# A change to a kernel

A Trainium2 kernel in Tile for eight cores. Each change is traced through the code before it is run; then its result is given, and at the end why.

## The inputs

From the reference program:

~~~python
kernel_name = 'mk_seq_preln_d1_jaxref_r8_c1e600'
_drawn_inputs = setup_float32
def setup_float32(seed: int=0):
    np.random.seed(seed)
    _w = jnp.asarray
    def _L0_attn_setup():
        import jax, jax.numpy as jnp
        import numpy as np
        import math
        N_HEADS = 16
        def _rope_tables(seq_len, head_dim):
            pos = jnp.arange(seq_len, dtype=jnp.float32)
            freqs = jnp.exp(jnp.arange(0, head_dim, 2, dtype=jnp.float32) * (-math.log(10000.0) / head_dim))
            angles = pos[:, None] * freqs[None, :]
            cos_emb = jnp.zeros((seq_len, head_dim), jnp.float32).at[:, 0::2].set(jnp.cos(angles))
            sin_emb = jnp.zeros((seq_len, head_dim), jnp.float32).at[:, 1::2].set(jnp.sin(angles))
            return (cos_emb, sin_emb)
        key = jax.random.key(0)
        ks = jax.random.split(key, 5)
        B, S, D = (2, 256, 128)
        scale = 1.0 / math.sqrt(D)
        return {'x': jax.random.normal(ks[0], (B, S, D), jnp.float32), 'Wq': jax.random.normal(ks[1], (D, D), jnp.float32) * scale, 'Wk': jax.random.normal(ks[2], (D, D), jnp.float32) * scale, 'Wv': jax.random.normal(ks[3], (D, D), jnp.float32) * scale, 'Wo': jax.random.normal(ks[4], (D, D), jnp.float32) * scale}
    _L0_attn_in = _L0_attn_setup()
    def _L0_ffn_setup():
        import jax, jax.numpy as jnp
        import numpy as np
        B, S, H, F, E = (4, 256, 128, 512, 8)
        key = jax.random.key(0)
        ks = jax.random.split(key, 8)
        s = 1.0 / np.sqrt(H)
        sf = 1.0 / np.sqrt(F)
        return {'x': jax.random.normal(ks[0], (B, S, H), jnp.float32), 'wr': jax.random.uniform(ks[1], (H, E), jnp.float32, -s, s), 'br': jax.random.uniform(ks[2], (E,), jnp.float32, -s, s), 'w1': jax.random.uniform(ks[3], (E, H, F), jnp.float32, -s, s), 'b1': jax.random.uniform(ks[4], (E, F), jnp.float32, -s, s), 'w2': jax.random.uniform(ks[5], (E, F, H), jnp.float32, -sf, sf), 'b2': jax.random.uniform(ks[6], (E, H), jnp.float32, -sf, sf)}
    _L0_ffn_in = _L0_ffn_setup()
    _d = {'L0_attn_x': _L0_attn_in['x'], 'L0_attn_Wq': _L0_attn_in['Wq'], 'L0_attn_Wk': _L0_attn_in['Wk'], 'L0_attn_Wv': _L0_attn_in['Wv'], 'L0_attn_Wo': _L0_attn_in['Wo'], 'L0_ffn_wr': _L0_ffn_in['wr'], 'L0_ffn_br': _L0_ffn_in['br'], 'L0_ffn_w1': _L0_ffn_in['w1'], 'L0_ffn_b1': _L0_ffn_in['b1'], 'L0_ffn_w2': _L0_ffn_in['w2'], 'L0_ffn_b2': _L0_ffn_in['b2']}
    _x0 = _d['L0_attn_x']
    _d['L0_attn_x'] = jax.random.normal(jax.random.fold_in(jax.random.key(0), 1), (4, 1024, 128), dtype=_x0.dtype)
    del _x0
    return _d
def setup_float32(seed=0):
    import zlib
    import numpy as np
    out = dict(_drawn_inputs(seed))
    spreads = {}
    factors = {'L0_ffn_b1': 3.119}
    for name, (base, spread) in spreads.items():
        noise = np.random.default_rng([zlib.crc32(name.encode()), seed]).standard_normal(out[name].shape)
        drawn = base * np.exp(spread * noise) if base else spread * noise
        out[name] = jnp.asarray(drawn.astype(out[name].dtype))
    for name, factor in factors.items():
        out[name] = (out[name] * factor).astype(out[name].dtype)
    return out
def setup_inputs():
    return {k: jnp.asarray(v).astype(jnp.bfloat16) for k, v in setup_float32(0).items()}
~~~

## The kernel

This version passes the check below.

~~~python
import math
import ml_dtypes
import numpy as np
import concourse.bass as bass
from concourse import mybir
DT = mybir.dt
A = mybir.AluOpType
AF = mybir.ActivationFunctionType
AX = mybir.AxisListType.X
ENG = mybir.EngineType
BF, F32, F16 = DT.bfloat16, DT.float32, DT.float16
S, D, H, HD, E, F = 1024, 128, 16, 8, 8, 512
EPS = 1e-5
NT = 4
P = "L0_attn_"
G = "L0_ffn_"
def input_shard_spec():
    return {P + "x": (("core_a", "core_b"), None, None)}
def _tables():
    pos = np.arange(S, dtype=np.float64)
    fr = np.exp(np.arange(0, HD, 2, dtype=np.float64) * (-math.log(10000.0) / HD))
    ang = pos[:, None] * fr[None, :]
    t = np.zeros((2, 128, 512), np.float64)
    for half in range(2):
        for q in range(NT):
            tok = half * 512 + np.arange(128) * NT + q
            cols = q * 128 + np.arange(128)
            for j in range(4):
                for i in range(4):
                    t[half, 32 * j + 2 * i, cols] = np.cos(ang[tok, i])
                    t[half, 32 * j + 2 * i + 1, cols] = -np.sin(ang[tok, i])
                t[half, 32 * j + 8, cols] = 1.0
    sel = np.zeros((128, 512), np.float32)
    for h in range(H):
        g, j = divmod(h, 4)
        for r in range(8):
            sel[h * 8 + 2 * (r // 2), g * 128 + 32 * j + r] = 1.0
    ident = np.eye(128, dtype=np.float32)
    cb = np.concatenate([sel, ident], 1).astype(ml_dtypes.bfloat16)
    bcol = np.zeros((128, 1), np.float32)
    for j in range(4):
        bcol[32 * j + 8] = 1.0
    iota = np.tile(np.arange(8, dtype=np.float32)[None], (128, 1))
    cf = np.concatenate([bcol, iota], 1).astype(np.float32)
    return t.astype(np.float16), cb, cf
def kernel(tc, ins, outs):
    nc = tc.nc
    tab_np, cb_np, cf_np = _tables()
    tab_d = nc.inline_tensor(tab_np, name="rope_tab")
    cb_d = nc.inline_tensor(cb_np, name="const_bf")
    cf_d = nc.inline_tensor(cf_np, name="const_f32")
    x_d = ins[P + "x"]
    out = outs[0]
    V = nc.vector
    kp = tc.sbuf_pool(name="keep", bufs=1)
    wp = tc.sbuf_pool(name="work", bufs=2)
    ep = tc.sbuf_pool(name="pexp", bufs=5)
    ppv = tc.psum_pool(name="ppv", bufs=1)
    pms = tc.psum_pool(name="pms", bufs=1)
    with kp as kp, wp as wp, ep as ep, ppv as ppv, pms as pms:
        with tc.manual_schedule(engines={ENG.PE, ENG.Activation, ENG.DVE, ENG.SP}):
            _body(tc, nc, ins, out, x_d, tab_d, cb_d, cf_d, kp, wp, ep, ppv, pms)
def _body(tc, nc, ins, out, x_d, tab_d, cb_d, cf_d, kp, wp, ep, ppv, pms):
    V, T, ACT, PL = nc.vector, nc.tensor, nc.scalar, nc.gpsimd
    psc_cm = tc.psum_pool(name="psc", bufs=2)
    psc = psc_cm.__enter__()
    def view(ap, shape, dt):
        ap = ap[: shape[0], :]
        if dt == BF:
            ap = ap.bitcast(BF)
        ap = ap[:, : int(np.prod(shape[1:]))]
        if len(shape) == 3:
            ap = ap.rearrange("p (a b) -> p a b", b=shape[2])
        return ap
    def ms(shape, dt=F32):
        return view(pms.tile([128, 512], F32, name="ms")[:], shape, dt)
    half = nc.sync.partition_id() % 2
    hs = [half, 1 - half]
    xo = [kp.tile([128, 4, 128], BF, name=f"xo{s}") for s in range(2)]
    tab = [kp.tile([128, 512], F16, name=f"tab{s}") for s in range(2)]
    cb = kp.tile([128, 640], BF, name="cb")
    cf = kp.tile([128, 9], F32, name="cf")
    wq = kp.tile([128, 128], BF, name="wq")
    wk = kp.tile([128, 128], BF, name="wk")
    wv = kp.tile([128, 128], BF, name="wv")
    wo_ = kp.tile([128, 128], BF, name="wo_")
    w1 = kp.tile([128, E, F], BF, name="w1")
    w2 = [kp.tile([128, E, 128], BF, name=f"w2_{c}") for c in range(4)]
    wr = kp.tile([128, E], BF, name="wr")
    br = kp.tile([1, E], BF, name="br")
    b1 = kp.tile([E, F], BF, name="b1")
    b2 = kp.tile([E, 128], BF, name="b2")
    xr = x_d[0].rearrange("(h p q) d -> h p q d", h=2, q=NT)
    sel, ident = cb[:, 0:512], cb[:, 512:640]
    bcol, iota8 = cf[:, 0:1], cf[:, 1:9]
    ACT.dma_start(out=wq[:], in_=ins[P + "Wq"][:, :])
    ACT.dma_start(out=cb[:], in_=cb_d[:, :])
    SP = nc.sync
    SP.dma_start(out=xo[0][:], in_=xr[bass.ds(hs[0], 1)].squeeze(0))
    SP.dma_start(out=wk[:], in_=ins[P + "Wk"][:, :])
    SP.dma_start(out=xo[1][:], in_=xr[bass.ds(hs[1], 1)].squeeze(0))
    SP.dma_start(out=tab[0][:], in_=tab_d[bass.ds(hs[0], 1)].squeeze(0))
    SP.dma_start(out=cf[:], in_=cf_d[:, :])
    SP.dma_start(out=wv[:], in_=ins[P + "Wv"][:, :])
    SP.dma_start(out=tab[1][:], in_=tab_d[bass.ds(hs[1], 1)].squeeze(0))
    SP.dma_start(out=wo_[:], in_=ins[P + "Wo"][:, :])
    SP.dma_start(out=wr[:], in_=ins[G + "wr"][:, :])
    SP.dma_start(out=br[:], in_=ins[G + "br"][:].unsqueeze(0))
    SP.dma_start(out=b1[:], in_=ins[G + "b1"][:, :])
    SP.dma_start(out=b2[:], in_=ins[G + "b2"][:, :])
    SP.dma_start(out=w1[:], in_=ins[G + "w1"][:, :, :].rearrange("e h f -> h e f"))
    w2r = ins[G + "w2"][:, :, :].rearrange("e (c f) h -> c f e h", c=4)
    for c in range(4):
        SP.dma_start(out=w2[c][:], in_=w2r[c])
    epsc = kp.tile([128, 1], F32, name="epsc")
    PL.memset(epsc[:], EPS)
    scr = kp.tile([128, 1], F32, name="scr")
    vsp = [kp.tile([128, 4, H, 9], BF, name=f"vsp{s}") for s in range(2)]
    PL.memset(vsp[0][:], 1.0)
    mhalf = kp.tile([128, 4], F32, name="mhalf")
    PL.memset(mhalf[:], -0.5)
    ones_b = kp.tile([1, 128], BF, name="ones_b")
    PL.memset(ones_b[:], 1.0)
    PL.memset(vsp[1][:], 1.0)
    xnT = [kp.tile([128, 4, 128], BF, name=f"xnT{s}") for s in range(2)]
    ksp = [[kp.tile([128, 512], BF, name=f"ksp{g}{s}") for s in range(2)] for g in range(4)]
    q0 = [kp.tile([128, 128], BF, name=f"q0{g}") for g in range(4)]
    qsp = [None] + [kp.tile([128, 4, 128], BF, name=f"qsp{b}") for b in range(1, 4)]
    wtq = kp.tile([128, 512], BF, name="wtq")
    wtk = kp.tile([128, 512], BF, name="wtk")
    wvT = kp.tile([128, 128], BF, name="wvT")
    woT = kp.tile([128, 128], BF, name="woT")
    ACT.activation(scr[:], epsc[:], AF.Sqrt)
    pw = psc.tile([128, 3, 512], F32, name="sc")
    T.matmul(pw[:, 0, :], lhsT=wq[:], rhs=sel, start=True, stop=True)
    ACT.activation(wtq[:], pw[:, 0, :], AF.Copy)
    pj = psc.tile([128, 3, 512], F32, name="sc")
    T.matmul(pj[:, 0, :], lhsT=wk[:], rhs=sel, start=True, stop=True)
    pre = ppv.tile([128, 512], F32, name="pv")
    def spin0(n, cols):
        for _ in range(n):
            T.matmul(pre[:, 0:cols], lhsT=ident, rhs=sel[:, 0:cols], start=True, stop=True)
    spin0(4, 512)
    class LN:
        pass
    ln = []
    for s in range(2):
        o = LN()
        o.st = kp.tile([128, 4, 6], F32, name=f"st{s}")
        o.m2, o.d2, o.v2, o.rs, o.ve = (kp.tile([128, 4], F32, name=f"{n}{s}") for n in ("m2", "d2", "v2", "rs", "ve"))
        o.xn = [kp.tile([128, 128], BF, name=f"xn{s}{q}") for q in range(4)]
        ln.append(o)
    def bnst(s):
        for q in range(4):
            V.bn_stats(ln[s].st[:, q, :], xo[s][:, q, :])
    def var(s):
        o = ln[s]
        V.tensor_tensor(o.d2[:], o.st[:, :, 1], o.st[:, :, 4], A.subtract)
        V.tensor_tensor(o.v2[:], o.st[:, :, 2], o.st[:, :, 5], A.add)
        V.tensor_tensor(o.d2[:], o.d2[:], o.d2[:], A.mult)
        V.scalar_tensor_tensor(o.v2[:], o.d2[:], 32.0, o.v2[:], A.mult, A.add)
    def mean(s):
        o = ln[s]
        V.tensor_tensor(o.m2[:], o.st[:, :, 1], o.st[:, :, 4], A.add)
        V.tensor_scalar(o.m2[:], o.m2[:], 0.5, None, A.mult)
    def norm(s, q):
        o = ln[s]
        V.tensor_scalar(o.xn[q][:], xo[s][:, q, :], o.m2[:, q : q + 1], o.rs[:, q : q + 1], A.subtract, A.mult)
    bnst(0)
    var(0)
    mean(0)
    ACT.activation(ln[0].ve[:], ln[0].v2[:], AF.Sqrt, scale=1.0 / 128, bias=epsc[:])
    ACT.activation(wtk[:], pj[:, 0, :], AF.Copy)
    ACT.activation(scr[:], epsc[:], AF.Exp)
    def bn1(q):
        V.bn_stats(ln[1].st[:, q, :], xo[1][:, q, :])
    bn1(0)
    V.reciprocal(ln[0].rs[:], ln[0].ve[:])
    pt = ms([128, 4, 128], BF)
    for q in range(4):
        norm(0, q)
        T.transpose(pt[:, q, :], ln[0].xn[q][:], ident)
        spin0(1 if q < 3 else 5, 128)
    bn1(1)
    bn1(2)
    bn1(3)
    V.tensor_copy(xnT[0][:], pt)
    var(1)
    V.tensor_scalar(ln[1].ve[:], ln[1].v2[:], 1.0 / 128, EPS, A.mult, A.add)
    PL.tensor_tensor(ln[1].rs[:], ln[1].ve[:], mhalf[:], A.pow)
    mean(1)
    def kproj(g, s, dst):
        T.matmul(
            dst,
            lhsT=wtk[:, g * 128 : g * 128 + 128],
            rhs=xnT[s][:].rearrange("p q t -> p (q t)"),
            start=True,
            stop=True,
        )
        V.scalar_tensor_tensor(ksp[g][s][:], dst, bcol, tab[s][:], A.add, A.mult)
    def qmm(b, g, dst):
        T.matmul(dst, lhsT=wtq[:, g * 128 : g * 128 + 128], rhs=xnT[0][:, b, :], start=True, stop=True)
    def qblock(b):
        dst = ms([128, 4, 128])
        for g in range(4):
            qmm(b, g, dst[:, g, :])
        V.tensor_tensor(
            qsp[b][:], dst, tab[0][:, b * 128 : b * 128 + 128].unsqueeze(1).to_broadcast([128, 4, 128]), A.mult
        )
    def vproj(s):
        pp = ms([128, 4, 128])
        for q in range(4):
            T.matmul(pp[:, q, :], lhsT=xnT[s][:, q, :], rhs=wvT[:], start=True, stop=True)
        V.tensor_copy(vsp[s][:, :, :, 0:8], pp.rearrange("p q (h r) -> p q h r", r=8))
    def q0rope(g):
        V.tensor_tensor(q0[g][:], pj[:, 2, g * 128 : g * 128 + 128], tab[0][:, 0:128], A.mult)
    def full_ppv():
        return ppv.tile([128, 512], F32, name="pv")
    qmm(0, 0, pj[:, 1, 0:128])
    V.tensor_tensor(q0[0][:], pj[:, 1, 0:128], tab[0][:, 0:128], A.mult)
    kproj(0, 0, pw[:, 0, :])
    for g in range(1, 4):
        qmm(0, g, pj[:, 2, g * 128 : g * 128 + 128])
    q0rope(1)
    kproj(1, 0, full_ppv()[:])
    T.matmul(pj[:, 0, 0:128], lhsT=wv[:], rhs=ident, start=True, stop=True)
    ACT.activation(wvT[:], pj[:, 0, 0:128], AF.Copy)
    for g in range(2, 4):
        q0rope(g)
    def start1():
        for q in range(4):
            norm(1, q)
        kproj(2, 0, ms([128, 512]))
    def start2():
        pt = view(full_ppv()[:], [128, 4, 128], BF)
        for q in range(4):
            T.transpose(pt[:, q, :], ln[1].xn[q][:], ident)
        vproj(0)
        V.tensor_copy(xnT[1][:], pt)
    def wo_t():
        pp = ms([128, 128])
        T.matmul(pp, lhsT=wo_[:], rhs=ident, start=True, stop=True)
        V.tensor_copy(woT[:], pp)
    def qb(b):
        return lambda: qblock(b)
    def kp_(g, s):
        return lambda: kproj(g, s, ms([128, 512]))
    chain = [
        ("M", 0, 1 if f is wo_t else 4, f)
        for f in (
            start1, start2, kp_(3, 0), kp_(0, 1), kp_(1, 1), lambda: vproj(1),
            kp_(2, 1), kp_(3, 1), qb(1), wo_t, qb(2), qb(3),
        )
    ]
    pvt = {}
    ctxq = [kp.tile([128, 128], BF, name=f"ctxq{b}") for b in range(4)]
    def qk(grp, warm=0):
        sc = psc.tile([128, 3, 512], F32, name="sc")
        for _ in range(warm):
            T.matmul(sc[:, 2, :], lhsT=ident, rhs=sel, start=True, stop=True)
        for a in range(4):
            for u, (b, g, m, j) in enumerate(grp):
                q = q0[g][32 * j : 32 * j + 32, :] if b == 0 else qsp[b][32 * j : 32 * j + 32, g, :]
                T.matmul(
                    sc[:, u, a * 128 : a * 128 + 128],
                    lhsT=ksp[g][m][32 * j : 32 * j + 32, a * 128 : a * 128 + 128],
                    rhs=q,
                    start=True,
                    stop=True,
                )
        n = len(grp)
        pe = ep.tile([128, 3, 512], BF, name="pe")
        ACT.activation(pe[:, :n, :], sc[:, :n, :], AF.Exp, scale=1.0 / math.sqrt(HD))
        return pe
    def normctx(b, h0, h1):
        n = h1 - h0
        rc = wp.tile([128, n, 1], F32, name="rc")
        V.reciprocal(rc[:], pvt[b][0][:, h0:h1, 8:9])
        V.tensor_tensor(
            ctxq[b][:, h0 * 8 : h1 * 8].rearrange("p (j r) -> p j r", r=8),
            pvt[b][0][:, h0:h1, 0:8],
            rc[:].to_broadcast([128, n, 8]),
            A.mult,
        )
    def two_runs(full, c0):
        step = 144 - c0
        return full[:, c0 : c0 + 2 * step].rearrange("p (a c) -> p a c", a=2)[:, :, 0:9]
    def pv(unit, pe, u):
        b, g, m, j = unit
        h = 4 * g + j
        first = b not in pvt
        if first:
            full = ppv.tile([128, 512], F32, name="pv")
            pvt[b] = full[:, 0:144].rearrange("p (h r) -> p h r", r=9), full
        for a in range(4):
            T.matmul(
                two_runs(pvt[b][1], 9 * h),
                lhsT=pe[:, u, a * 128 : a * 128 + 128],
                rhs=vsp[m][:, a, h, :].unsqueeze(1).to_broadcast([128, 2, 9]),
                start=first and a == 0,
                stop=m == 1 and a == 3,
                skip_group_check=True,
            )
    x1s = [kp.tile([128, 128], F32, name=f"x1_{b}") for b in range(4)]
    ohs = [kp.tile([128, E], F32, name=f"oh_{b}") for b in range(4)]
    ohTs = [kp.tile([E, 128], BF, name=f"ohT_{b}") for b in range(4)]
    hst = [kp.tile([128, 4, 128], F32, name=f"hst_{b}") for b in range(3)]
    hT = [[kp.tile([128, 2, 128], BF, name=f"hT_{b}{c}") for c in range(2)] for b in range(4)]
    ob = [kp.tile([128, n, 128], BF, name=f"ob{n}{i}") for i, n in enumerate((2, 1, 1))]
    env = {}
    def ctx_t(b, pt):
        T.matmul(pt, lhsT=ctxq[b][:], rhs=ident, start=True, stop=True)
        cT = wp.tile([128, 128], BF, name="cT")
        V.tensor_copy(cT[:], pt)
        env["cT", b] = cT
    def wo(b, py):
        T.matmul(py, lhsT=env["cT", b][:], rhs=woT[:], start=True, stop=True)
        x1 = x1s[b]
        V.tensor_tensor(x1[:], py, xo[0][:, b, :], A.add)
        st2 = wp.tile([128, 6], F32, name="st2")
        mv = wp.tile([128, 2], F32, name="mv")
        V.bn_stats(st2[:], x1[:])
        V.bn_aggr(mv[:], st2[:])
        ve = wp.tile([128, 1], F32, name="ve")
        V.tensor_scalar(ve[:], mv[:, 1:2], EPS, None, A.add)
        r2 = wp.tile([128, 1], F32, name="r2")
        PL.tensor_tensor(r2[:], ve[:], mhalf[:, 0:1], A.pow)
        env["ln", b] = mv, r2
    def ln_post(b):
        mv, r2 = env["ln", b]
        xn2 = wp.tile([128, 128], F32, name="xn2")
        V.tensor_scalar(xn2[:], x1s[b][:], mv[:, 0:1], r2[:], A.subtract, A.mult)
        hi = wp.tile([128, 128], BF, name="hi")
        V.tensor_copy(hi[:], xn2[:])
        lo = wp.tile([128, 128], BF, name="lo")
        V.tensor_tensor(lo[:], xn2[:], hi[:], A.subtract)
        env["hl", b] = hi, lo
    def x_t(b, px, st):
        for i in range(2):
            T.matmul(px[:, i, :], lhsT=env["hl", b][i][:], rhs=ident, start=st, stop=True, skip_group_check=True)
        xT = wp.tile([128, 2, 128], BF, name="xT")
        V.tensor_copy(xT[:], px)
        env["xT", b] = xT
    def router(b, pr, st):
        xT = env["xT", b]
        T.matmul(pr, lhsT=xT[:, 0, :], rhs=wr[:], start=st, stop=False, skip_group_check=True)
        T.matmul(pr, lhsT=xT[:, 1, :], rhs=wr[:], start=False, stop=False, skip_group_check=True)
        T.matmul(pr, lhsT=ones_b[:], rhs=br[:], start=False, stop=True, skip_group_check=True)
        m8 = wp.tile([128, 8], F32, name="m8")
        i8 = wp.tile([128, 8], DT.uint32, name="i8")
        lg = wp.tile([128, E], F32, name="lg")
        V.tensor_copy(lg[:], pr)
        V.max(m8[:], lg[:])
        V.max_index(i8[:], m8[:], lg[:])
        oh = wp.tile([128, E], BF, name="oh")
        V.tensor_scalar(oh[:], iota8, i8[:, 0:1], None, A.is_equal)
        PL.tensor_copy(ohs[b][:], oh[:])
        env["oh", b] = oh
    def oh_t(b, po):
        T.matmul(po, lhsT=env["oh", b][:], rhs=ident, start=True, stop=True)
        V.tensor_copy(ohTs[b][:], po)
    def xm_alloc(b):
        env["xm", b] = [wp.tile([128, 4, 128], BF, name=f"xm{i}") for i in range(2)]
        return env["xm", b]
    def xm_mul(b, i, mask):
        V.tensor_tensor(
            env["xm", b][i][:], mask, env["xT", b][:, 0, :].unsqueeze(1).to_broadcast([128, 4, 128]), A.mult
        )
    def f1mm(b, fc, e, dst):
        if e < E:
            T.matmul(
                dst,
                lhsT=w1[:, e, fc * 128 : fc * 128 + 128],
                rhs=env["xm", b][e // 4][:, e % 4, :],
                start=e == 0,
                stop=False,
            )
        else:
            T.matmul(dst, lhsT=b1[:, fc * 128 : fc * 128 + 128], rhs=ohTs[b][:], start=False, stop=True)
    def masks(b, pm):
        oh = env["oh", b]
        for e in range(E):
            T.transpose(pm[:, e, :], oh[:, e : e + 1].to_broadcast([128, 128]), ident)
        xm_alloc(b)
        for i in range(2):
            xm_mul(b, i, pm[:, 4 * i : 4 * i + 4, :])
    f1 = []
    free = [True]
    def f1_push(b):
        def part(c2, lo, hi):
            def go():
                if lo == 0:
                    env["ph"] = ms([128, 2, 128])
                for k in range(lo, hi):
                    f1mm(b, 2 * c2 + k // 9, k % 9, env["ph"][:, k // 9, :])
                if hi == 18:
                    V.tensor_copy(hst[b][:, 2 * c2 : 2 * c2 + 2, :], env["ph"])
            return go
        for c2 in range(2):
            f1.extend([(k == 2, part(c2, 6 * k, 6 * k + 6)) for k in range(3)])
    def spin(n):
        cur = pvt[max(pvt)][1] if pvt else None
        for _ in range(n):
            if cur is not None:
                T.matmul(
                    cur[:, 144:248], lhsT=ident, rhs=sel[:, 0:104], start=False, stop=False, skip_group_check=True
                )
    def masks_f1(b):
        masks(b, ms([128, 8, 128], BF))
    def oh_f1(b):
        oh_t(b, ms([E, 128]))
        f1_push(b)
    def ffn_chain(b):
        def reg(c0, c1):
            return pvt[b + 1][1][:, c0:c1]
        return [
            ("M", 1, 1, lambda: ctx_t(b, ms([128, 128]))),
            ("M", 1, 1, lambda: wo(b, ms([128, 128]))),
            ("N", 1, 0, lambda: ln_post(b)),
            ("P", 1, 2, lambda: x_t(b, reg(256, 512).rearrange("p (a t) -> p a t", a=2), False)),
            ("P", 1, 0, lambda: router(b, reg(248, 256), False)),
            ("M", 2, 8, lambda: masks_f1(b)),
            ("M", 1, 1, lambda: oh_f1(b)),
        ]
    units = []
    for b in range(4):
        if b == 0:
            order = [(g, m) for m in range(2) for g in range(4)]
        else:
            order = [(g, m) for g in range(4) for m in range(2)]
        units += [(b, g, m, j) for g, m in order for j in range(4)]
    groups = [units[i : i + 3] for i in range(0, len(units), 3)]
    tick = [0]
    def choose():
        tick[0] += 1
        did, n, fns = False, 0, []
        if chain:
            kind, delay, cost, fn = chain[0]
            if tick[0] >= env.get("last", 0) + delay and (kind != "M" or free[0]):
                chain.pop(0)
                fns.append(fn)
                env["last"] = tick[0]
                did = kind == "M"
                n = cost * 128
        if not did and f1:
            free[0], fn = f1.pop(0)
            fns.insert(0, fn)
            n += 683
        return n, fns
    def fill(want=880):
        n, fns = choose()
        spin(-(-(want - n) // 104))
        for fn in fns:
            fn()
    pes = [qk(groups[0])]
    fill()
    pes.append(qk(groups[1], 3))
    fill()
    todo = []
    for i, grp in enumerate(groups):
        if i + 2 < len(groups):
            pes.append(qk(groups[i + 2], 2 if i < 2 else 0))
        todo += [(unit, pes[i], u) for u, unit in enumerate(grp)]
        done = None
        while todo and done is None:
            unit, pe, u = todo.pop(0)
            pv(unit, pe, u)
            if unit[1:] == (3, 1, 3):
                done = unit[0]
        n, fns = choose()
        if i + 2 < len(groups):
            spin(-(-(880 - n) // 104))
        if done is not None:
            normctx(done, 0, 16)
            if done < 3:
                chain += ffn_chain(done)
                env["last"] = tick[0]
        for fn in fns:
            fn()
    print("left", len(f1), len(chain))
    while chain:
        fill(0)
    psc_cm.__exit__(None, None, None)
    with tc.psum_pool(name="pt", bufs=4) as ptl, tc.psum_pool(name="pch", bufs=2) as pch:
        _tail(locals())
def _tail(L):
    class O:
        pass
    o = O()
    o.__dict__.update(L)
    tc, nc, V, T, ACT, PL, SP = o.tc, o.nc, o.V, o.T, o.ACT, o.PL, o.SP
    env, kp, wp, ptl, hT, hst, ohTs, ohs, x1s, ob, w2, b2, ident = (
        o.env, o.kp, o.wp, o.ptl, o.hT, o.hst, o.ohTs, o.ohs, o.x1s, o.ob, o.w2, o.b2, o.ident
    )
    ms = o.ms
    def bank():
        return ptl.tile([128, 512], F32, name="t")[:]
    def cbank(shape, dt=F32):
        return o.view(o.pch.tile([128, 512], F32, name="c")[:], shape, dt)
    def gelu(b, c2, src):
        ACT.activation(hT[b][c2][:], src, AF.Gelu)
    for b in range(2):
        for c2 in range(2):
            gelu(b, c2, hst[b][:, 2 * c2 : 2 * c2 + 2, :])
    def ffn1(b):
        for c2 in range(2):
            ph = cbank([128, 2, 128])
            for c in range(2):
                for e in range(9):
                    o.f1mm(b, 2 * c2 + c, e, ph[:, c, :])
                    if e in (2, 5, 8):
                        yield
            gelu(b, c2, ph)
    pfs = {}
    def select(b, eh):
        pr = wp.tile([128, 4, 128], BF, name=f"prod{eh}")
        pfv = pfs[b][eh].rearrange("p (e h) -> p e h", e=4)
        if eh == 0:
            for e in range(4):
                ACT.activation(pr[:, e, :], pfv[:, e, :], AF.Copy, scale=ohs[b][:, e : e + 1])
        else:
            V.tensor_tensor(pr[:], pfv, ohs[b][:, 4:8].unsqueeze(2).to_broadcast([128, 4, 128]), A.mult)
        env["prod", b, eh] = pr
    def mm2(b):
        pfs[b] = [bank() for _ in range(2)]
        order = [(eh, c) for eh in range(2) for c in range(4)]
        if b == 3:
            order = [(0, 0), (0, 1), (1, 0), (1, 1), (0, 2), (0, 3), (1, 2), (1, 3)]
        for eh, c in order:
            T.matmul(
                pfs[b][eh],
                lhsT=hT[b][c // 2][:, c % 2, :],
                rhs=w2[c][:, 4 * eh : 4 * eh + 4, :].rearrange("p e h -> p (e h)"),
                start=c == 0,
                stop=c == 3,
            )
            if c == 3:
                select(b, eh)
            yield
    def acc2(b):
        po = o.ppv.tile([128, 512], F32, name="pv")[:, 0:128]
        prod = [env["prod", b, eh] for eh in range(2)]
        T.matmul(po, lhsT=ohTs[b][:], rhs=b2[:], start=True, stop=False)
        if b < 3:
            V.tensor_tensor(prod[0][:], prod[0][:], prod[1][:], A.add)
            prod = prod[:1]
        n = 4 * len(prod)
        for e in range(n):
            T.matmul(po, lhsT=ident, rhs=prod[e // 4][:, e % 4, :], start=False, stop=e == n - 1)
        V.tensor_tensor(ob[max(b - 1, 0)][:, b if b < 2 else 0, :], po, x1s[b][:], A.add)
        yield
    def bg():
        while o.f1:
            o.f1.pop(0)[1]()
            yield
        for c2 in range(2):
            gelu(2, c2, hst[2][:, 2 * c2 : 2 * c2 + 2, :])
        yield from mm2(0)
        yield from mm2(1)
        yield from acc2(0)
        yield from mm2(2)
        yield from acc2(1)
    w = bg()
    def more(n):
        for _ in range(n):
            next(w, None)
    more(2)
    o.ctx_t(3, cbank([128, 128]))
    more(2)
    o.wo(3, cbank([128, 128]))
    more(9)
    o.ln_post(3)
    more(1)
    o.x_t(3, cbank([128, 2, 128]), True)
    more(2)
    o.router(3, cbank([128, 8]), True)
    more(4)
    o.masks(3, ms([128, 8, 128], BF))
    more(3)
    o.oh_t(3, cbank([E, 128]))
    for _ in ffn1(3):
        pass
    more(100)
    dst = o.out[:, :, :].flatten().rearrange("(r p q) -> p r q", r=8, p=128)
    ev = [kp.tile([128, 8, n * 128], BF, name=f"ev{i}") for i, n in enumerate((2, 1, 1))]
    def exchange(i):
        n = (2, 1, 1)[i] * 128
        c0 = (0, 256, 384)[i]
        src = ob[i][:].rearrange("p t d -> p (t d)")
        with tc.collective(replica_groups=[list(range(8))], shared_outs=[ev[i][:]], sems=1) as cc:
            (recv,) = cc.sems
            inc = cc.remote_dma_broadcast_einops(ev[i][:], src, remote_sem=recv, repeat="R p f -> S p R f")
            cc.wait_inc(recv, inc if isinstance(inc, int) else 16, acquire=[ev[i][:]])
        SP.dma_start(out=dst[:, :, c0 : c0 + n], in_=ev[i][:])
    exchange(0)
    m3 = mm2(3)
    for _ in range(4):
        next(m3)
    for _ in acc2(2):
        pass
    exchange(1)
    for _ in m3:
        pass
    for _ in acc2(3):
        pass
    exchange(2)
~~~

## The check

Each version is built for the chip and then run in the instruction-level simulator with its race detector on. The run must end, and the outputs must be finite and agree with the reference within bounds. A version can fail by a data race, a semaphore race, a deadlock, NaN or inf, wrong values, a read of memory that it has not written, or a refusal by the build. The simulator fills memory that was never written with NaN and refuses most reads of bytes that still belong to an earlier tile. Tile gives a tile its slot at its first write; tiles of one tag take their slots in the order in which the code first writes them, while other ready work may be reordered; a deadlock over slots is found when the kernel is built. The race detector takes semaphore waits and drains, with what follows from them, as order. Queue order serves between TensorE's matmuls and transposes, except in the row-tile case below; on another engine it does not order a compute instruction's write after an earlier compute instruction's read, whatever the distance. It also counts as data races, when nothing orders them, two engines on one PSUM bank and 32-partition quadrant, reads included; two matmuls from different row tiles of one tiling mode into one bank and quadrant; and two Pool instructions in which different Q7 cores both read or both write the same 16 partitions, the cores being counted from each operand's start partition. A wait on an engine's compute instruction covers its earlier compute instructions. Most reads of SBUF or PSUM bytes last written under another tensor's name are refused, padding included.

## Change 1, to the kernel above

~~~diff
--- before.py
+++ after.py
@@ -9,6 +9,7 @@
 AX = mybir.AxisListType.X
 ENG = mybir.EngineType
 BF, F32, F16 = DT.bfloat16, DT.float32, DT.float16
+LIMIT = 60.0
 S, D, H, HD, E, F = 1024, 128, 16, 8, 8, 512
 EPS = 1e-5
 NT = 4
@@ -245,16 +246,96 @@
         return lambda: qblock(b)
     def kp_(g, s):
         return lambda: kproj(g, s, ms([128, 512]))
+    wtg = kp.tile([128, 2, 64], BF, name="wtg")
+    def guard(s):
+        if s == 0:
+            for i, w in enumerate((wtq, wtk)):
+                PL.tensor_copy(
+                    wtg[:, i, :].rearrange("p (h r) -> p h r", r=4),
+                    w[:].rearrange("p (h r) -> p h r", r=32)[:, :, 0:8:2],
+                )
+        dst = ms([128, 512])
+        T.matmul(
+            dst,
+            lhsT=wtg[:].rearrange("p a b -> p (a b)"),
+            rhs=xnT[s][:].rearrange("p q t -> p (q t)"),
+            start=True,
+            stop=True,
+        )
+        V.tensor_reduce(gmax[:, s : s + 1], dst, axis=AX, op=A.max, apply_absolute_value=True)
+    def flag():
+        gm = kp.tile([128, 1], BF, name="gm")
+        gr = kp.tile([1, 128], F32, name="gr")
+        gp = kp.tile([1, 64], F32, name="gp")
+        gb = kp.tile([1, 16], F32, name="gb")
+        g1 = kp.tile([1, 1], F32, name="g1")
+        V.tensor_tensor(gm[:], gmax[:, 0:1], gmax[:, 1:2], A.max)
+        row = ms([1, 128])
+        T.matmul(row, lhsT=gm[:], rhs=ident, start=True, stop=True)
+        V.tensor_copy(gr[:], row)
+        V.tensor_tensor(gp[:], gr[:, 0:64], gr[:, 64:128], A.mult)
+        V.reduce_sum(gb[:], gp[:].rearrange("p (h r) -> p h r", r=4), axis=AX)
+        V.reduce_max(g1[:], gb[:], axis=AX)
+        V.tensor_scalar(unsafe[:], g1[:], LIMIT * math.sqrt(HD), None, A.is_gt)
+    def slow(nlast):
+        nm = len(groups) - nlast
+        V.memset(spread[:], 0.0)
+        for b in range(4):
+            for g in range(4):
+                qa = q0[g][:] if b == 0 else qsp[b][:, g, :]
+                for j in range(4):
+                    r = slice(32 * j, 32 * j + 32)
+                    sc = psc.tile([128, 3, 512], F32, name="sc")
+                    for m in range(2):
+                        T.matmul(sc[:, m, :], lhsT=qa[r, :], rhs=ksp[g][m][r, :], start=True, stop=True)
+                    mx = wp.tile([128, 1], F32, name="mx")
+                    V.reduce_max(mx[:], sc[:, 0:2, :].rearrange("p a b -> p (a b)"), axis=AX)
+                    c = g * 128 + 32 * j + 8
+                    V.tensor_scalar(spread[:, c : c + 1], mx[:], -1.0, None, A.mult)
+                pm = ms([128, 128])
+                T.matmul(pm, lhsT=spread[:, g * 128 : g * 128 + 128], rhs=ident, start=True, stop=True)
+                V.tensor_tensor(qa, qa, pm, A.add)
+        bank = pvt[3]
+        for b in range(4):
+            pvt[b] = bank
+        seen = set()
+        redo = [list(l) for l in f1_done]
+        for i in range(nm):
+            pe = qk(groups[i], pe=pslow[i % 2])
+            for u, unit in enumerate(groups[i]):
+                b = unit[0]
+                pv(unit, pe, u, first=b not in seen)
+                seen.add(b)
+                if unit[1:] == (3, 1, 3):
+                    normctx(b, 0, 16)
+                    steps = [
+                        lambda: ctx_t(b, ms([128, 128])),
+                        lambda: wo(b, ms([128, 128])),
+                        lambda: ln_post(b),
+                        lambda: x_t(b, ms([128, 2, 128]), True),
+                        lambda: router(b, ms([128, E]), True),
+                        lambda: masks(b, ms([128, 8, 128], BF)),
+                        lambda: oh_t(b, ms([E, 128])),
+                    ]
+                    for fn in steps[: len(steps) - (len(chain) if b == 2 else 0)] + redo[b]:
+                        fn()
+        for i in range(nm, len(groups)):
+            qk(groups[i], pe=pes[i])
     chain = [
         ("M", 0, 1 if f is wo_t else 4, f)
         for f in (
             start1, start2, kp_(3, 0), kp_(0, 1), kp_(1, 1), lambda: vproj(1),
             kp_(2, 1), kp_(3, 1), qb(1), wo_t, qb(2), qb(3),
+            lambda: guard(0), lambda: guard(1), flag,
         )
     ]
+    gmax = kp.tile([128, 2], F32, name="gmax")
+    unsafe = kp.tile([1, 1], DT.int32, name="unsafe")
+    spread = kp.tile([128, 512], BF, name="spread")
+    pslow = [kp.tile([128, 3, 512], BF, name=f"pslow{i}") for i in range(2)]
     pvt = {}
     ctxq = [kp.tile([128, 128], BF, name=f"ctxq{b}") for b in range(4)]
-    def qk(grp, warm=0):
+    def qk(grp, warm=0, pe=None):
         sc = psc.tile([128, 3, 512], F32, name="sc")
         for _ in range(warm):
             T.matmul(sc[:, 2, :], lhsT=ident, rhs=sel, start=True, stop=True)
@@ -269,7 +350,8 @@
                     stop=True,
                 )
         n = len(grp)
-        pe = ep.tile([128, 3, 512], BF, name="pe")
+        if pe is None:
+            pe = ep.tile([128, 3, 512], BF, name="pe")
         ACT.activation(pe[:, :n, :], sc[:, :n, :], AF.Exp, scale=1.0 / math.sqrt(HD))
         return pe
     def normctx(b, h0, h1):
@@ -285,11 +367,11 @@
     def two_runs(full, c0):
         step = 144 - c0
         return full[:, c0 : c0 + 2 * step].rearrange("p (a c) -> p a c", a=2)[:, :, 0:9]
-    def pv(unit, pe, u):
+    def pv(unit, pe, u, first=None):
         b, g, m, j = unit
         h = 4 * g + j
-        first = b not in pvt
-        if first:
+        if first is None and b not in pvt:
+            first = True
             full = ppv.tile([128, 512], F32, name="pv")
             pvt[b] = full[:, 0:144].rearrange("p (h r) -> p h r", r=9), full
         for a in range(4):
@@ -297,7 +379,7 @@
                 two_runs(pvt[b][1], 9 * h),
                 lhsT=pe[:, u, a * 128 : a * 128 + 128],
                 rhs=vsp[m][:, a, h, :].unsqueeze(1).to_broadcast([128, 2, 9]),
-                start=first and a == 0,
+                start=bool(first) and a == 0,
                 stop=m == 1 and a == 3,
                 skip_group_check=True,
             )
@@ -308,37 +390,41 @@
     hT = [[kp.tile([128, 2, 128], BF, name=f"hT_{b}{c}") for c in range(2)] for b in range(4)]
     ob = [kp.tile([128, n, 128], BF, name=f"ob{n}{i}") for i, n in enumerate((2, 1, 1))]
     env = {}
+    def held(name, b, shape, dt):
+        if (name, b) not in env:
+            env[name, b] = kp.tile(shape, dt, name=f"{name}h_{b}")
+        return env[name, b]
     def ctx_t(b, pt):
         T.matmul(pt, lhsT=ctxq[b][:], rhs=ident, start=True, stop=True)
-        cT = wp.tile([128, 128], BF, name="cT")
+        cT = held("cT", b, [128, 128], BF)
         V.tensor_copy(cT[:], pt)
         env["cT", b] = cT
     def wo(b, py):
         T.matmul(py, lhsT=env["cT", b][:], rhs=woT[:], start=True, stop=True)
         x1 = x1s[b]
         V.tensor_tensor(x1[:], py, xo[0][:, b, :], A.add)
-        st2 = wp.tile([128, 6], F32, name="st2")
-        mv = wp.tile([128, 2], F32, name="mv")
+        st2 = held("st2", b, [128, 6], F32)
+        mv = held("mv", b, [128, 2], F32)
         V.bn_stats(st2[:], x1[:])
         V.bn_aggr(mv[:], st2[:])
-        ve = wp.tile([128, 1], F32, name="ve")
+        ve = held("ve", b, [128, 1], F32)
         V.tensor_scalar(ve[:], mv[:, 1:2], EPS, None, A.add)
-        r2 = wp.tile([128, 1], F32, name="r2")
+        r2 = held("r2", b, [128, 1], F32)
         PL.tensor_tensor(r2[:], ve[:], mhalf[:, 0:1], A.pow)
         env["ln", b] = mv, r2
     def ln_post(b):
         mv, r2 = env["ln", b]
-        xn2 = wp.tile([128, 128], F32, name="xn2")
+        xn2 = held("xn2", b, [128, 128], F32)
         V.tensor_scalar(xn2[:], x1s[b][:], mv[:, 0:1], r2[:], A.subtract, A.mult)
-        hi = wp.tile([128, 128], BF, name="hi")
+        hi = held("hi", b, [128, 128], BF)
         V.tensor_copy(hi[:], xn2[:])
-        lo = wp.tile([128, 128], BF, name="lo")
+        lo = held("lo", b, [128, 128], BF)
         V.tensor_tensor(lo[:], xn2[:], hi[:], A.subtract)
         env["hl", b] = hi, lo
     def x_t(b, px, st):
         for i in range(2):
             T.matmul(px[:, i, :], lhsT=env["hl", b][i][:], rhs=ident, start=st, stop=True, skip_group_check=True)
-        xT = wp.tile([128, 2, 128], BF, name="xT")
+        xT = held("xT", b, [128, 2, 128], BF)
         V.tensor_copy(xT[:], px)
         env["xT", b] = xT
     def router(b, pr, st):
@@ -346,22 +432,21 @@
         T.matmul(pr, lhsT=xT[:, 0, :], rhs=wr[:], start=st, stop=False, skip_group_check=True)
         T.matmul(pr, lhsT=xT[:, 1, :], rhs=wr[:], start=False, stop=False, skip_group_check=True)
         T.matmul(pr, lhsT=ones_b[:], rhs=br[:], start=False, stop=True, skip_group_check=True)
-        m8 = wp.tile([128, 8], F32, name="m8")
-        i8 = wp.tile([128, 8], DT.uint32, name="i8")
-        lg = wp.tile([128, E], F32, name="lg")
+        m8 = held("m8", b, [128, 8], F32)
+        i8 = held("i8", b, [128, 8], DT.uint32)
+        lg = held("lg", b, [128, E], F32)
         V.tensor_copy(lg[:], pr)
         V.max(m8[:], lg[:])
         V.max_index(i8[:], m8[:], lg[:])
-        oh = wp.tile([128, E], BF, name="oh")
+        oh = held("oh", b, [128, E], BF)
         V.tensor_scalar(oh[:], iota8, i8[:, 0:1], None, A.is_equal)
         PL.tensor_copy(ohs[b][:], oh[:])
         env["oh", b] = oh
     def oh_t(b, po):
         T.matmul(po, lhsT=env["oh", b][:], rhs=ident, start=True, stop=True)
         V.tensor_copy(ohTs[b][:], po)
-    def xm_alloc(b):
-        env["xm", b] = [wp.tile([128, 4, 128], BF, name=f"xm{i}") for i in range(2)]
-        return env["xm", b]
+    for b in range(4):
+        env["xm", b] = [kp.tile([128, 4, 128], BF, name=f"xm{b}{i}") for i in range(2)]
     def xm_mul(b, i, mask):
         V.tensor_tensor(
             env["xm", b][i][:], mask, env["xT", b][:, 0, :].unsqueeze(1).to_broadcast([128, 4, 128]), A.mult
@@ -381,14 +466,15 @@
         oh = env["oh", b]
         for e in range(E):
             T.transpose(pm[:, e, :], oh[:, e : e + 1].to_broadcast([128, 128]), ident)
-        xm_alloc(b)
         for i in range(2):
             xm_mul(b, i, pm[:, 4 * i : 4 * i + 4, :])
     f1 = []
+    f1_done = [[], [], []]
     free = [True]
     def f1_push(b):
         def part(c2, lo, hi):
             def go():
+                f1_done[b].append(go)
                 if lo == 0:
                     env["ph"] = ms([128, 2, 128])
                 for k in range(lo, hi):
@@ -458,6 +544,13 @@
     fill()
     todo = []
     for i, grp in enumerate(groups):
+        if i == len(groups) - 2:
+            while not free[0]:
+                fill(0)
+            assert not todo
+            reg = nc.values_load(unsafe[0:1, 0:1], engines=[ENG.PE, ENG.Activation, ENG.DVE, ENG.Pool], min_val=0, max_val=1)
+            with tc.If(reg != 0):
+                slow(2)
         if i + 2 < len(groups):
             pes.append(qk(groups[i + 2], 2 if i < 2 else 0))
         todo += [(unit, pes[i], u) for u, unit in enumerate(grp)]
@@ -477,7 +570,6 @@
                 env["last"] = tick[0]
         for fn in fns:
             fn()
-    print("left", len(f1), len(chain))
     while chain:
         fill(0)
     psc_cm.__exit__(None, None, None)
~~~

### Trace

1. Hunks in order.
 - `LIMIT` is added.
 - `wtg`, `guard(s)`, `flag()` and `slow(nlast)` are added. Among others, they touch the `ms` bank, `psc` slots, tag `mx`, and the new `keep` tiles `gm`, `gr`, `gp`, `gb`, `g1`, `gmax`, `unsafe`, `spread` and `pslow`. Three items join `chain`.
 - `qk` takes an optional `pe`, and `pv` an optional `first`.
 - `held` moves eleven `work` tags to one `keep` tile per block, and `xm` is allocated up front.
 - `f1_done` records finished FFN parts.
 - Before group 41, a drain of `free`, a register load and `tc.If(reg != 0)` around `slow(2)` appear. The print goes.

2. Names and writers of `guard`. `gmax` is created after the `def`, but the call comes later from `chain`, so the closure finds it. In `wtg`, `w[:].rearrange("p (h r) -> p h r", r=32)[:, :, 0:8:2]` picks columns 32h+0,2,4,6. `wtq` and `wtk` are fully written by ACT from `pw` and `pj` before the chain starts. `i`=0 fills columns 0..63 and `i`=1 fills 64..127, so all 128 stationary columns are written. Both operands are SBUF, legal on Pool, and start at partition 0, so each Q7 core keeps its own partitions. The engine crossings are tile accesses that Tile tracks.

3. `guard` matmul: K=128, M=128, N=512 fp32, exactly one 2 KiB bank of `ms`. `xnT[0]` is written in the prologue and `xnT[1]` by `start2`, chain item 2; `guard` is item 13. The reduce reads one PSUM input and writes one fp32 column of `gmax` per `s`. Both columns exist before `flag`.

4. `flag`: `row` is [1,128], from `lhsT=gm[:]` with M=1. `gr` copies all 128 entries; `gp` multiplies 64 by 64 on partition 0; `gb` sums groups of four in fp32; `g1` takes the maximum; `unsafe` is int32 0 or 1. There is no bf16 accumulation, and every byte read has a writer.

5. Which way does the branch go? The entries of q and k are roughly unit normal: layer-normed x times weights scaled by 1/sqrt(128). A maximum over 1024 tokens is near 3.5 to 4.5. Four products of about 12 to 20 sum to about 50 to 80, against 60·sqrt(8)=169.7. The flag should be 0, so `slow` is built but skipped. Its construction must still be legal.

6. Do three more chain items push an FFN step past the life of its `ppv` bank? Group i takes tick i+3.
 - Items 1..15 take ticks 1..15. Block 0 finishes at unit 31, in group 10 (tick 13), and appends its chain. `guard(1)` runs at 14, `flag` at 15, `ctx_t(0)` at 16, `x_t` at 19, `router` at 20, masks at 22, `oh` at 23. `pvt[1]` lives until group 21, so 19 and 20 fit.
 - Block 1 finishes in group 21 (tick 24). f1 parts hold `free` false at 24 and 25. `ctx_t(1)` runs at 27, `wo` at 28, `ln_post` at 29, `x_t` at 30, `router` at 31, masks at 33, `oh` at 34. `pvt[2]` ends in group 31 (tick 34) and `pvt[3]` begins later, so 30 and 31 fit.
 - Block 2: ticks 35, 36, 37, 38, 39. At 40 part 3 of f1 closes `free`; part 5 opens it at 42; masks run at 43.
 The slip stays inside each bank's life.

7. State at group 41: 128 units make 43 groups, so 41 is `len(groups) - 2`. Tick 43 has passed, `free[0]` is True, and `chain` holds only `oh_f1(2)`. Block 2 ended exactly at unit 95, the last of group 31, so `todo` is empty after each later group and the assertion holds. `pes` has 43 entries.

8. Does the If body write something first that later code reads? `pslow`, `spread` and `mx` are written and read inside only. The `held` tiles of blocks 0..2 are already in `env`, since block 2 has done six steps and `steps[:7-1]` repeats six. `redo[b]` is reached only for b 0..2, because groups 0..40 end at unit 122, short of 127. `pes[41]`, `pes[42]`, `qsp`, `q0` and `pvt[3]` were written outside. A skipped branch leaves every later read with its earlier writer.

9. Build legality of `slow`: `sc[:, m, :]` is 512 fp32 per bank for K=32. Operands `qa[r, :]` and `ksp[g][m][r, :]` share start partition 32j. `V.tensor_tensor(qa, qa, pm, A.add)` has one PSUM input, as the Trainium skill's PSUM page requires of VectorE. `spread` column 32j+8 meets the ones row of `ksp` made by `bcol`, and q there was zero, so the shift is sound if the branch is taken. Successive j alternate `psc` slots, and reuse waits for the VectorE read, so row tiles do not meet in one bank.

10. Accumulation flags outside the branch: `first is None and b not in pvt` gives True only for a block's first unit; later units give `bool(None)`, False. This equals the old start sequence. Inside the branch, `first=b not in seen` clears the shared bank once per block. The Trainium skill's PSUM page says `first_mm` clears bits of the whole bank while data stays, so units 123..127 afterwards accumulate onto bits set since unit 96, taken or not.

11. Slots: `held` names end in `h_b`, distinct from `oh_0`, `st0`, `xn00` and `ve0`. Each is a single slot in `keep` with no rotation, so no release is awaited. In the tail, `held` creates block 3's tiles at first use, and `xm3i` already exists. Growth is roughly 25 KiB per partition over a base near 110 KiB, well below 208.

12. The register load names PE, Activation, DVE and Pool, which are all the engines `slow` uses; SP has no work inside. `unsafe` is written by VectorE at tick 15, dozens of instructions earlier, and is a Tile tile, so the load can be ordered after it. Whether the builder accepts `reg != 0` inside `manual_schedule` is not decided by the printed lines.

13. Weighing: no fault is found in the fast path, whose ticks, banks and start flags keep their order. The riskiest new access is the four-engine load of `unsafe`, closed by `V.tensor_scalar(unsafe[:], g1[:], ...)` running from `flag` long before. The residual doubt is the If itself, in building and slot release. The forecast is a pass.

Verdict before the run: it passes the check (chance of passing: 71 in 100).

### Result

The version passed the check.

## Why change 1 passed

A near version deadlocked:

~~~text
concourse.bass_interp.DeadlockException: Deadlock detected!
Tile oh_0_290 (needed by I-1062, InstTensorCopy from kernel.py::443) is waiting for a slot of tag 'oh_0' (without tag= or offset=, a tile's tag is its name) of pool 'keep' (bufs=1); all of that tag's slots are held by oh_0_1060.
Tile oh_1_291 (needed by I-1497, InstTensorCopy from kernel.py::443) is waiting for a slot of tag 'oh_1' (without tag= or offset=, a tile's tag is its name) of pool 'keep' (bufs=1); all of that tag's slots are held by oh_1_1495.
[cut]
~~~

From that version to this one:

~~~diff
--- before.py
+++ after.py
@@ -393,5 +393,5 @@
     def held(name, b, shape, dt):
         if (name, b) not in env:
-            env[name, b] = kp.tile(shape, dt, name=f"{name}_{b}")
+            env[name, b] = kp.tile(shape, dt, name=f"{name}h_{b}")
         return env[name, b]
     def ctx_t(b, pt):
~~~

Block-wise scratch moved from pool `work` into pool `keep`, which has `bufs=1` and already holds `ohs`, named `oh_{b}`. A tile without a tag takes its name as tag, as the message says, so the name chosen in `held` decides whether two tiles share one slot.

With `name=f"{name}_{b}"`, `held("oh", 0, ...)` also gets tag `oh_0`. It takes the slot first, at `V.tensor_scalar(oh[:], iota8, ...)`. Then `PL.tensor_copy(ohs[b][:], oh[:])` is the first write of `ohs[0]`, so it needs that slot, while it still has to read the tile holding it. The holder cannot be released before the copy, nor the copy run before the release. The message fits: `oh_0_290`, needed by `I-1062, InstTensorCopy`, waits on `oh_0_1060`; `oh_1` repeats the pattern.

`name=f"{name}h_{b}"` gives `ohh_0`, which no other `keep` tile bears. Before the change `oh` lived in `work` under tag `oh`, so the pools kept them apart. The rule comes from the message and from slots being given at first write. The near version's deadlock was found at build, so no program reaches a chip.

The trace in hindsight. The forecast was right. Step 11 decided it: `held` names "end in `h_b`, distinct from `oh_0`". It did not spell out the cycle a shared tag would cause.

Step 1 is false: "eleven `work` tags". `held` takes thirteen: cT, st2, mv, ve, r2, xn2, hi, lo, xT, m8, i8, lg, oh. Step 11 is false: "base near 110 KiB"; the printed tiles of the old kernel sum to about 95 KiB. Its growth of "roughly 25 KiB" is too high as well: the new tiles add about 24 KiB, but the scratch and `xm` tags that leave `work` free about 8 KiB, so the net is about 16 KiB. Neither changes the verdict. Step 10 is inexact for unit 123: it is (g, m, j) = (3, 0, 3), the first unit of head 15, whose columns still have clear bits after unit 96, so its first matmul overwrites, as it should; only what follows on those columns accumulates.

The ticks of step 6 recount correctly, up to masks at 43. Step 5 rests on an estimate of the inputs; the value of the flag is not printed, so whether `slow` executed is not shown. The pass settles step 12's doubt about building `tc.If(reg != 0)`.

To carry over. When scratch tiles move into a `bufs=1` pool under generated names, compare every generated name with the names already in that pool; a tile whose first write reads the current holder of the same tag can never get its slot.
